# A change to a kernel

A Trainium2 kernel in Tile. Each change is traced through the code before it is run; then its result is given, and at the end why.

## The inputs

From the reference program:

~~~python
kernel_name = 'mk_gnn_resnorm_d1_gnn_r8_859a8e'
_drawn_inputs = setup_inputs
def setup_inputs(seed: int=0):
    np.random.seed(seed)
    _w = jnp.asarray
    def _rec_inputs():
        import jax
        import jax.numpy as jnp
        _gk = jax.random.key(seed)
        x = -0.0003713 + 1 * jax.random.normal(jax.random.fold_in(_gk, 1), (12500, 128), jnp.float32)
        src = jax.random.randint(jax.random.fold_in(_gk, 2), (200000,), 0, 12500, jnp.int32)
        dst = jax.random.randint(jax.random.fold_in(_gk, 3), (200000,), 0, 12500, jnp.int32)
        _o = jnp.argsort(dst, stable=True)
        src = src[_o]
        dst = dst[_o]
        edge_type_8 = jax.random.randint(jax.random.fold_in(_gk, 12), (200000,), 0, 8, jnp.int32)
        return (x, src, dst, edge_type_8)
    x, src, dst, edge_type_8 = _rec_inputs()
    def _L0_gnn_setup():
        import jax, jax.numpy as jnp
        import numpy as np
        N_NODES = 12500
        N_EDGES = 200000
        HIDDEN = 128
        N_REL = 8
        N_BASES = 8
        N_LAYERS = 2
        def _rgcn_conv(x, src, dst, et, basis, comp, root, bias):
            W = jnp.einsum('rb,bio->rio', comp, basis)
            xw = jnp.einsum('ni,rio->nro', x, W)
            msgs = xw[src, et]
            seg = dst * N_REL + et
            summed = jax.ops.segment_sum(msgs, seg, num_segments=N_NODES * N_REL)
            cnt = jax.ops.segment_sum(jnp.ones((msgs.shape[0],), x.dtype), seg, num_segments=N_NODES * N_REL)
            mean = summed / jnp.maximum(cnt, 1.0)[:, None]
            agg = mean.reshape(N_NODES, N_REL, HIDDEN).sum(axis=1)
            return agg + x @ root + bias
        key = jax.random.key(seed)
        ks = jax.random.split(key, 8)
        x = jax.random.normal(ks[0], (N_NODES, HIDDEN), dtype=jnp.float32)
        edge_index = jax.random.randint(ks[1], (2, N_EDGES), 0, N_NODES, dtype=jnp.int64)
        edge_type = jax.random.randint(ks[2], (N_EDGES,), 0, N_REL, dtype=jnp.int64)
        s = 1.0 / np.sqrt(HIDDEN)
        basis = jax.random.normal(ks[3], (N_LAYERS, N_BASES, HIDDEN, HIDDEN), dtype=jnp.float32) * s
        comp = jax.random.normal(ks[4], (N_LAYERS, N_REL, N_BASES), dtype=jnp.float32) * (1.0 / np.sqrt(N_BASES))
        root = jax.random.normal(ks[5], (N_LAYERS, HIDDEN, HIDDEN), dtype=jnp.float32) * s
        bias = jnp.zeros((N_LAYERS, HIDDEN), dtype=jnp.float32)
        return {'x': x, 'edge_index': edge_index, 'edge_type': edge_type, 'basis': basis, 'comp': comp, 'root': root, 'bias': bias}
    _L0_gnn_all = _L0_gnn_setup()
    _L0_gnn_in = {k: v for k, v in _L0_gnn_all.items() if k in ('basis', 'comp', 'root', 'bias')}
    del _L0_gnn_all
    return {'x': x, 'src': src, 'dst': dst, 'edge_type_8': edge_type_8, 'L0_gnn_basis': _L0_gnn_in['basis'], 'L0_gnn_comp': _L0_gnn_in['comp'], 'L0_gnn_root': _L0_gnn_in['root'], 'L0_gnn_bias': _L0_gnn_in['bias']}
def setup_inputs(seed=0):
    import zlib
    import numpy as np
    out = dict(_drawn_inputs(seed))
    spreads = {'L0_gnn_bias': (0.0, 0.1)}
    factors = {}
    for name, (base, spread) in spreads.items():
        noise = np.random.default_rng([zlib.crc32(name.encode()), seed]).standard_normal(out[name].shape)
        drawn = base * np.exp(spread * noise) if base else spread * noise
        out[name] = jnp.asarray(drawn.astype(out[name].dtype))
    for name, factor in factors.items():
        out[name] = (out[name] * factor).astype(out[name].dtype)
    return out
~~~

## The kernel

This version passes the check below. Parts that the changes do not touch are left out, as marked.

~~~python
from contextlib import ExitStack
import concourse.bass as bass
import concourse.tile as tile
from concourse import mybir
from concourse.masks import make_identity
from concourse._compat import with_exitstack
F32 = mybir.dt.float32
F16 = mybir.dt.float16
I32 = mybir.dt.int32
BF16 = mybir.dt.bfloat16
AF = mybir.ActivationFunctionType
ALU = mybir.AluOpType
# ... lines 13 to 29 left out
):
    nc = tc.nc
    P = 128
# ... lines 33 to 77 left out
    nc.gpsimd.iota(jmp, pattern=[[1, P]], base=0, channel_multiplier=-1)
# ... lines 79 to 81 left out
    nc.gpsimd.iota(lo_io, pattern=[[1, P]], base=0, channel_multiplier=0,
                   allow_small_or_imprecise_dtypes=True)
    hk_io = const.tile([P, NT * R], F16, name="hk_io")
    nc.gpsimd.iota(hk_io, pattern=[[1, NT * R]], base=0, channel_multiplier=0,
                   allow_small_or_imprecise_dtypes=True)
    spare = const.tile([P, 1], F32, name="spare")
    nc.gpsimd.iota(spare, pattern=[[0, 1]], base=SPARE, channel_multiplier=1,
# ... lines 89 to 266 left out
class Plan:
    def __init__(self, tc, lanes):
        nc = tc.nc
        self.engines = {"PE": nc.tensor, "ACT": nc.scalar, "DVE": nc.vector, "POOL": nc.gpsimd, "SP": nc.sync}
        self.sems = {e: tc.alloc_semaphore(f"s_{e}") for e in self.engines}
        self.lanes = {}
        for kind, n in lanes.items():
            for i in range(n):
                self.sems[kind, i] = tc.alloc_semaphore(f"s_{kind}{i}")
            self.lanes[kind] = [n, 0]
        self.ops = []
        self.count = {p: 0 for p in self.sems}
        self.writer, self.readers = {}, {}
        self.known = {e: {} for e in self.engines}
        self.signals = {e: set() for e in self.engines}
        self.lazy = False
    def mark(self, eng):
        self.signals[eng].add(self.count[eng])
    def add(self, eng, emit, reads=(), writes=(), lane=None, n=1, after=()):
        raw, war = {}, {}
        writes = list(writes) + [c for c in reads if c[0] in self.banks]
        def need(d, op):
            proc, at = self.ops[op][0:2]
            d[proc] = max(d.get(proc, 0), at)
        me = len(self.ops)
        for c in (*reads, *after):
            if c in self.writer:
                need(raw, self.writer[c])
        for c in writes:
            if c in self.writer:
                need(raw, self.writer[c])
            for op in self.readers.get(c, ()):
                need(war, op)
        for c in reads:
            self.readers.setdefault(c, []).append(me)
        for c in writes:
            self.writer[c] = me
            self.readers[c] = []
        if lane is not None:
            k, i = self.lanes[lane]
            proc = (lane, i)
            self.lanes[lane][1] = (i + 1) % k
            if self.count[proc]:
                need(war, self.last[proc])
            step = 16 * n
        else:
            proc, step = eng, 1
            if eng == "PE":
                raw.pop(eng, None)
                war.pop(eng, None)
        known = self.known[eng]
        waits = {}
        for d, exact in ((raw, True), (war, False)):
            for p, at in d.items():
                if known.get(p, 0) >= at or waits.get(p, 0) >= at:
                    continue
                if p in self.signals and (self.lazy or not exact):
                    later = [a for a in self.signals[p] if a >= at]
                    at = min(later) if later else at
                waits[p] = max(at, waits.get(p, 0))
        for p in list(waits):
            for o in waits:
                if o != p and self.seen[o, waits[o]].get(p, 0) >= waits[p]:
                    del waits[p]
                    break
        for p, at in waits.items():
            if p in self.signals:
                self.signals[p].add(at)
            for o, a in self.seen[p, at].items():
                known[o] = max(known.get(o, 0), a)
            known[p] = max(known.get(p, 0), at)
        self.count[proc] += step
        at = self.count[proc]
        self.seen[proc, at] = dict(known)
        if lane is not None:
            self.last[proc] = me
        self.ops.append((proc, at, eng, emit, waits))
    seen = None
    last = None
    banks = ("ps", "py", "po", "pt", "ct")
    def emit(self):
        value = {e: {a: i + 1 for i, a in enumerate(sorted(s))} for e, s in self.signals.items()}
        end = max(i for i, op in enumerate(self.ops) if op[2] == "SP")
        for i, (proc, at, eng, emit, waits) in enumerate(self.ops):
            if i == end:
                self.landed(False)
            for p, a in sorted(waits.items(), key=str):
                self.engines[eng].wait_ge(self.sems[p], value[p][a] if p in value else a)
            ins = emit()
            if proc != eng:
                for x in ins if isinstance(ins, list) else [ins]:
                    x.then_inc(self.sems[proc], 16)
            elif at in value[eng]:
                ins.then_inc(self.sems[eng], 1)
    def landed(self, stores):
        for p in self.last:
            if (p[0] in ("hw", "aq")) == stores:
                self.engines["SP"].wait_ge(self.sems[p], self.count[p])
class Ring:
    def __init__(self, pool, n, shape, dtype, name):
        self.name, self.at = name, 0
        self.tiles = n if pool is None else [pool.tile(shape, dtype, name=f"{name}{i}") for i in range(n)]
    def take(self):
        i = self.at
        self.at = (i + 1) % len(self.tiles)
        return self.tiles[i], (self.name, i)
@with_exitstack
def ordered_path(
    ctx: ExitStack,
    tc: tile.TileContext,
    bad: bass.AP,
    x: bass.AP,
    src: bass.AP,
    dst: bass.AP,
    et: bass.AP,
    basis: bass.AP,
    comp: bass.AP,
    root: bass.AP,
    bias: bass.AP,
    out: bass.AP,
):
    nc = tc.nc
    P = 128
    N, D = x.shape
    E = src.shape[0]
    L, NB = basis.shape[0], basis.shape[1]
    R = comp.shape[1]
    NT = (N + P - 1) // P
    K = P // R
    T = -(-E // P)
    LAST = E - (T - 1) * P
    B = -(-T // P)
    BF = T // P
    TL = T - BF * P
    Q = 8
    NQ = -(-T // Q)
    G = 8
    NG = -(-T // G)
    GB = P // G
    HALO = 48
    C = P + 2 * HALO
    W = P + HALO
    S4 = 4
    AHEAD = 5
    CLOSE = 2
    LATE = 6
    H = R // 2
    S = 8
    GN = P * S
    NX = -(-N // GN)
    HA = 24
    FIRST = 10
    TABLE = 50
    SOLO = 50
    FLAG = 100
    SOON = 16
    DONE = NT - 4
    FULL = NQ - 4
    BT = 4
    CAP = 32
    NW = 40
    BU = P // CAP
    NTL = -(-NT // BU)
    TU = 4
    NU = -(-NTL // TU)
# ... lines 432 to 438 stand in the diff
    ROUTED = list(range(FROM + 10 * EVERY // NU + 2, 192, EVERY))
    NR = len(ROUTED)
    SORT = 96
    assert D == P and R * K == P and B == BF + 1 and 1 < TL and LAST < P and BF % 4 == 0 and Q == G and N % 2 == 0
    assert ROUTED[-1] < NQ - 4 and LATER % TURN == 0 and SORT + 2 * NR + 2 < NG - 16
    main = slice(HALO, HALO + P)
    const = ctx.enter_context(tc.tile_pool(name="const", bufs=1))
    dram = ctx.enter_context(tc.tile_pool(name="dram", bufs=1, space=DRAM))
    psum = ctx.enter_context(tc.tile_pool(name="psum", bufs=1, space=PSUM))
    def keep(shape, dtype, name):
        return const.tile(shape, dtype, name=name)
    y_d = dram.tile([N * R, D], F32, name="y_d")
    w_d = dram.tile([L, R * D, D], F32, name="w_d")
    idx = keep([P, B * P], I32, "idx")
    idy = keep([P, B * P], I32, "idy")
    kr = keep([P, B * P], F32, "kr")
    w = keep([P, B * P], F32, "w")
    near = keep([P, B * P], F32, "near")
    pos = keep([P, B, 2 * R], F32, "pos")
    w_sb = keep([P, L, R + 1, D], F32, "w_sb")
    bias_t = keep([P, L], F32, "bias_t")
    eps = keep([P, 1], F32, "eps")
    ones = keep([P, 1], F32, "ones")
    ident = keep([P, P], F32, "ident")
    id_h = keep([P, P], F16, "id_h")
    jmp = keep([P, P], I32, "jmp")
    iota_f = keep([P, 2 * P], F32, "iota_f")
    part = keep([P, 1], I32, "part")
    over = {}
    at = HA * P
    def early(n, dtype, name, cells):
        nonlocal at
        over[name] = (at, at + n, cells)
        at += n
        return lambda arena: arena[:, over[name][0]:over[name][1]].bitcast(dtype)
    eq_f = [early(S4 * 4 * C // 2, F16, f"eq{i}", [("eq", i, s) for s in range(S4)]) for i in range(2)]
    low_f = early(4 * C, I32, "low", ["low"])
    key_f = early(4 * C // 2, F16, "key", ["key"])
    b_f = early(L * NB * D, F32, "b_sb", [("b_sb", l) for l in range(L)])
    src_f = early(B * P, I32, "src_i", [("src", b) for b in range(B)] + [("src", BF, 1), ("pad", "src")])
    tu_f = [early(4 * P, F32, f"tu{i}", [("tu", i)] + [("tu", i, b) for b in range(4)]) for i in range(3)]
    dx_f = early(B * C, I32, "dx", [("dx", b) for b in range(B)] + [("dx", 0, n) for n in (1, 2, 3)]
                 + [("dx", BF, 1), ("pad", "dx")])
    ex_f = early(B * C, I32, "ex", [("ex", b) for b in range(B)] + [("ex", 0, n) for n in (1, 2, 3)]
                 + [("ex", BF, 1), ("pad", "ex")])
    arena = keep([P, max(at, NT * P)], F32, "arena")
    hT = arena[:, :NT * P]
    dx, ex = (f(arena).rearrange("p (b c) -> p b c", b=B) for f in (dx_f, ex_f))
    src_i = src_f(arena).rearrange("p (b c) -> p b c", b=B)
    b_sb = b_f(arena).rearrange("p (l c) -> p l c", l=L)
    key = key_f(arena).rearrange("p (b c) -> p b c", b=4)
    low = low_f(arena).rearrange("p (b c) -> p b c", b=4)
    turns = Ring(None, [f(arena).rearrange("p (b c) -> p b c", b=4) for f in tu_f], None, None, "tu")
    eqs = Ring(None, [f(arena).rearrange("p (s b c) -> p s b c", s=S4, b=4) for f in eq_f], None, None, "eq")
    def h_cells(j):
        return [("h", j)] + [c for a, b, cells in over.values() if a < (j + 1) * P and b > j * P for c in cells]
    room = [NT * P]
    room_c = [c for a, b, cells in over.values() if b > NT * P for c in cells]
    def later_on(n):
        room[0] += n
        assert room[0] <= at
        return arena[:, room[0] - n:room[0]]
    free_at = max(b for n, (a, b, _) in over.items() if n.startswith("tu"))
    free_c = [c for a, b, cells in over.values() if b > free_at for c in cells]
    sort_from, sort_c = free_at, []
    def part_of(n, *cell):
        nonlocal free_at
        free_at += n
        assert free_at <= at
        sort_c.append(cell)
        return arena[:, free_at - n:free_at], cell
    NV = NR * Q
    grp_b = part_of(NV, "grp")
    val_b = part_of(NV * 3 // 2, "val")
    rank_b = part_of(NV, "rank")
    ta_b, tb_b = part_of(NV, "ta"), part_of(NV, "tb")
    oh_b = [part_of(BT * NGR // 2, "oh", i) for i in range(4)]
    v_b = [part_of(BT * 3 * CAP // 2, "v", i) for i in range(4)]
    j_b = part_of(BT * CAP // 2, "j")
    count_b = part_of(BT * NGR, "count")
    lo_b = [part_of(CAP // 2, "lo", i) for i in range(2)]
    sc_b = [part_of(2 * CAP, "sc", i) for i in range(2)]
    tri_b, one_b = part_of(P // 2, "tri"), part_of(P // 2, "one")
    zero_b = part_of(P, "zero")
    which_b = [part_of(2 * NW, "which", i) for i in range(2)]
    room_c += sort_c
    comp_sb = keep([P, L * R * NB], F32, "comp_sb")
    first = keep([P, B], F32, "first")
    mine = keep([P, GB], F32, "mine")
    base = keep([P, B, GB // 2, 2], F32, "base")
    small = {n: keep([P, 1], t, n) for n, t in (
        ("nb_i", I32), ("nb_n", F32), ("p_in", I32), ("p_inf", F32), ("p_g", I32), ("p_gf", F32),
        ("p_r", I32), ("p_rf", F32), ("p_b", I32), ("p_bf", F32))}
    pick = keep([P, NB + K], F32, "pick")
    mix = keep([P, L * R], F32, "mix")
    mixer = keep([P, L * R, K], F32, "mixer")
    sel = keep([P, G, K], F32, "sel")
    spread = keep([P, B, GB], F32, "spread")
    rows_r = Ring(const, AHEAD + 2, [P, Q, D], F32, "rows")
    dm_t = keep([P, 2, Q * 2 * P], F32, "dm")
    sT_r = Ring(const, 2, [P, R, G, K], F32, "sT")
    pl_r = Ring(const, 3, [P, 2 * P], F32, "pl")
    ys_r = Ring(const, 4, [P, D], F32, "ys")
    carry_r = Ring(const, 2, [P, P], F32, "carry")
    id_k = keep([P, P], F32, "id_k")
    id_r = keep([P, P], F32, "id_r")
    nfirst = keep([P, B], F32, "nfirst")
    yr_r = Ring(const, 2, [P, R, D], F32, "y_row")
    xg_r = Ring(const, 2, [P, S, D], F32, "x_g")
    wide_r = Ring(const, 2, [P, GN], F32, "wide")
    st_r = Ring(const, 2, [P, S, nc.vector.BN_STATS_DIM + nc.vector.BN_AGGR_DIM + 1], F32, "st")
    bank = psum.tile([P, 4 * P], I32, name="cols")
    cols = bank[:, :P].bitcast(F16)
    key_p = bank[:, P:P + 2 * W].bitcast(F16).rearrange("p (b c) -> p b c", b=4)
    s_b = [(psum.tile([P, 4, P], F32, name=f"s{i}"), ("ps", i)) for i in range(2)]
    y_full = (psum.tile([P, 4, P], F32, name="y"), ("py", 0))
    y_b = [(y_full[0][:, 0, :], y_full[1])]
    po_b = [(psum.tile([P, 4, P], F32, name=f"po{i}"), ("po", i)) for i in range(2)]
    pt_b = (psum.tile([P, 4, P], F32, name="pt"), ("pt", 0))
    ct_b = (psum.tile([P, 4, P], F32, name="ct"), ("ct", 0))
    y_b.append((ct_b[0][:, 0, :], ct_b[1]))
    fails = keep([P, B + 6], F32, "fails")
    fix = keep([P, 3], F32, "fix")
    fix_i = keep([P, 1], I32, "fix_i")
    real = keep([P, B], F32, "real")
    part_f = keep([P, 1], F32, "part_f")
    span = keep([P, B], F32, "span")
    lsp = keep([P, 2], F32, "lsp")
    off = keep([P, B], F32, "off")
    o2 = keep([P, B], F32, "o2")
    nb_f = keep([1, 1], F32, "nb_f")
    plan = Plan(tc, {"hw": 8, "aq": 4, "gq": 4})
    plan.seen, plan.last = {}, {}
    def vec(emit, reads=(), writes=()):
        plan.add("DVE", emit, reads, writes)
    def act(emit, reads=(), writes=()):
        plan.add("ACT", emit, reads, writes)
    def pe(emit, reads=(), writes=()):
        plan.add("PE", emit, reads, writes)
    def pool(emit, reads=(), writes=()):
        plan.add("POOL", emit, reads, writes)
    def load(out_t, in_t, reads=(), writes=(), q="SP"):
        e = nc.sync if q == "SP" else nc.scalar
        plan.add(q, lambda: e.dma_start(out_t, in_t), reads, writes, lane="hw" if q == "SP" else "aq")
    def copy(out_t, in_t, reads, writes):
        act(lambda: nc.scalar.activation(out_t, in_t, AF.Copy), reads, writes)
    def vcopy(out_t, in_t, reads, writes):
        vec(lambda: nc.vector.tensor_copy(out_t, in_t), reads, writes)
    def in_turn(emits):
        def emit():
            for e in emits:
                last = e()
# ... lines 591 to 596 stand in the diff
    fix_rows, fix_dm = jmp.bitcast(F32), mixer_f
    fix_rows_c, fix_dm_c = ["jmp"], ["mixer"]
    y_done = [("y_d", j) for j in range(NT - 2)] + [("y_d", j, k) for j in (NT - 2, NT - 1) for k in (0, 1)]
    def gather(l, q):
        if q >= NQ or l == 1 and q in ROUTED:
            return
        t, cell = rows_r.take()
        rows_g[l, q] = (t, cell)
        ids = idx if l == 0 else idy
        b = q * Q // P
        reads = [("idy" if l else "idx", b)]
        if l == 0 and q == 0:
            reads = [("idx0", 0), ("idx0", Q // 2)]
        if l == 1 and q == 0:
            reads += y_done[:DONE]
        if l == 1 and q == SOON // Q:
            reads += y_done + ["fix_i"]
        table_t = x if l == 0 else y_d[:DONE * P * R, :] if q < SOON // Q else y_d
        fixes = l == 1 and q == SOON // Q
        def some(i0, i1):
            def emit():
                ins = []
                if fixes:
                    ins.append(nc.gpsimd.indirect_dma_start(
                        out=fix_rows, out_offset=None, in_=y_d,
                        in_offset=bass.IndirectOffsetOnAxis(ap=fix_i[:, 0:1], axis=0)))
                for i in range(i0, i1):
# ... lines 624 to 629 stand in the diff
        after = [("done", l)] if q >= NQ - LATE else []
        if q == NQ - 2:
            for h in range(2):
                plan.add("POOL", some(i0 + h * 4, i0 + h * 4 + 4), reads, [cell + (h,)], lane="gq", n=4, after=after)
        elif l == 1 and q == NQ - 1:
            for i in range(n):
                plan.add("POOL", some(i0 + i, i0 + i + 1), reads, [cell + (i,)], lane="gq", n=1, after=after)
        else:
            plan.add("POOL", some(i0, i0 + n), reads,
                     [cell + (0,), cell + (1,)] + (fix_rows_c if fixes else []), lane="gq",
                     n=n + fixes, after=after)
    def gathers(l, o):
        if o + AHEAD < NQ - LATE:
            gather(l, o + AHEAD)
        elif NQ - LATE <= o + CLOSE < NQ:
            gather(l, o + CLOSE)
        return o + CLOSE == NQ - 1
    def mixers():
        for op, val, a, f in ((ALU.logical_shift_right, 4, "p_b", "p_bf"), (ALU.bitwise_and, K - 1, "p_r", "p_rf")):
            vec(lambda op=op, val=val, a=a: nc.vector.tensor_single_scalar(small[a], part, val, op=op), ["part"], [a])
            vec(lambda a=a, f=f: nc.vector.tensor_copy(small[f], small[a]), [a], [f])
        vec(lambda: nc.vector.tensor_scalar(pick[:, :NB], iota_f[:, :NB], small["p_bf"], None, op0=ALU.is_equal),
            ["iota", "p_bf"], ["pick0"])
        vec(lambda: nc.vector.tensor_scalar(pick[:, NB:NB + K], iota_f[:, :K], small["p_rf"], None, op0=ALU.is_equal),
            ["iota", "p_rf"], ["pick1"])
        c3 = comp_sb.rearrange("p (m b) -> p m b", b=NB)
        vec(lambda: nc.vector.tensor_tensor(c3, c3, pick[:, None, :NB].to_broadcast([P, L * R, NB]), op=ALU.mult),
            ["pick0"], ["comp"])
        vec(lambda: nc.vector.tensor_reduce(mix, c3, axis=AX.X, op=ALU.add), ["comp"], ["mix"])
        vec(lambda: nc.vector.tensor_tensor(mixer, mix.unsqueeze(2).to_broadcast([P, L * R, K]),
                                            pick[:, None, NB:NB + K].to_broadcast([P, L * R, K]), op=ALU.mult),
            ["mix", "pick1"], ["mixer"])
    def weights(l, banks):
        o, oc = yr_r.tiles[l], ("y_row", l)
        of = o.rearrange("p r d -> p (r d)")
        for h in range(2):
            b, bc = banks[h]
            pe(lambda b=b, h=h: nc.tensor.matmul(b.rearrange("p t d -> p (t d)"),
                                                 mixer[:, l * R:(l + 1) * R, :].rearrange("p r k -> p (r k)"),
                                                 b_sb[:, l, h * 4 * P:(h + 1) * 4 * P], start=True, stop=True),
               ["mixer", ("b_sb", l)], [bc])
            copy(of[:, h * 4 * P:(h + 1) * 4 * P], b.rearrange("p t d -> p (t d)"), [bc], [oc + (h,)])
        load(w_d[l].rearrange("(p i) o -> p (i o)", i=R), of, [oc + (0,), oc + (1,)], [("w_d", l)])
        load(w_sb[:, l, :R, :], w_d[l].rearrange("(r i) o -> i r o", r=R), [("w_d", l)], [("w", l, r) for r in range(R)])
    def rows(a, t0, n, c0, c1):
        return bass.AP(tensor=a.tensor, offset=a.offset + t0 * P + c0, ap=[[P, n], [1, c1 - c0]])
    def blocks(a, b0, b1, c0, c1):
        return bass.AP(tensor=a.tensor, offset=a.offset + b0 * P * P + c0,
                       ap=[[P, P], [P * P, b1 - b0], [1, c1 - c0]])
    groups = [(0, 1)] + [(b, min(b + 4, B)) for b in range(1, B, 4)]
    def load_ends(b0, b1):
        for q, a, t, nm in (("ACT", dst, dx, "dx"), ("SP", et, ex, "ex")):
            load(t[:, b0:min(b1, BF), :], blocks(a, b0, min(b1, BF), -HALO, P + HALO), [],
                 [(nm, b) for b in range(b0, min(b1, BF))], q)
            if b1 == B:
                load(t[:TL - 1, BF, :], rows(a, BF * P, TL - 1, -HALO, P + HALO), [("pad", nm)], [(nm, BF)], q)
                load(t[TL - 1:TL, BF, :HALO + LAST], rows(a, T - 1, 1, -HALO, LAST), [("pad", nm)],
                     [(nm, BF, 1)], q)
    def ends(nm, b0, b1):
        return [(nm, b) for b in range(b0, b1)] + ([(nm, BF, 1)] if b1 == B else [])
    def start():
        for q, t in (("SP", 0), ("ACT", Q // 2)):
            load(idx[:, t:t + Q // 2], bass.AP(tensor=src.tensor, offset=src.offset + t * P,
                                               ap=[[1, P], [P, Q // 2], [1, 1]]), [], [("idx0", t)], q)
        load(src_i[:, 0, :], rows(src, 0, P, 0, P), [], [("src", 0)], "ACT")
        pool(lambda: nc.gpsimd.iota(jmp, pattern=[[1, P]], base=0, channel_multiplier=-1), [], ["jmp"])
        pool(lambda: nc.gpsimd.iota(part, pattern=[[0, 1]], base=0, channel_multiplier=1), [], ["part"])
        pool(lambda: nc.gpsimd.iota(iota_f, pattern=[[1, 2 * P]], base=0, channel_multiplier=0,
                                    allow_small_or_imprecise_dtypes=True), [], ["iota"])
        pool(lambda: nc.gpsimd.iota(dx[:, BF, :], pattern=[[1, C]], base=N - (TL - 1) * P - HALO - LAST,
                                    channel_multiplier=P), [], [("pad", "dx")])
        vec(lambda: nc.vector.memset(dx[0:1, 0, :HALO], -1), [], [("dx", 0)])
        vec(lambda: nc.vector.memset(ex[0:1, 0, :HALO], R), [], [("ex", 0)])
        vec(lambda: nc.vector.memset(src_i[:, BF, :], 0), [], [("pad", "src")])
        vec(lambda: nc.vector.memset(ex[:, BF, :], R), [], [("pad", "ex")])
        vec(lambda: nc.vector.tensor_scalar(ident, jmp, 0.0, None, op0=ALU.is_equal), ["jmp"], ["ident"])
        for q, a, t, nm in (("ACT", dst, dx, "dx"), ("SP", et, ex, "ex")):
            load(t[0:1, 0, HALO:], rows(a, 0, 1, 0, P + HALO), [], [(nm, 0, 1)], q)
            load(t[1:113, 0, :], rows(a, 1, 112, -HALO, P + HALO), [], [(nm, 0, 2)], q)
            load(t[113:P, 0, :], rows(a, 113, P - 113, -HALO, P + HALO), [], [(nm, 0, 3)], q)
# ... lines 710 to 724 left out
    def turned(by, dst_t, name, src_t, src_c, b0, b1, skip=0):
# ... lines 726 to 833 left out
    def where():
# ... lines 835 to 850 left out
        for b in range(B):
            vec(lambda b=b: nc.vector.tensor_scalar(base[:, b], iota_f[:, :GB].rearrange("p (a c) -> p a c", c=2),
                                                    64.0, float(b * P * GB // 2 - P), op0=ALU.mult, op1=ALU.add),
                ["iota"], [("base", b)])
        bc = [("base", b) for b in range(B)]
        vec(lambda: nc.vector.tensor_scalar(base[:, :, :, 1], base[:, :, :, 1], 64.0, None, op0=ALU.add), bc, ["base"])
        vec(lambda: nc.vector.tensor_tensor(pos.rearrange("p b g -> p (b g)"), pf,
                                            base.rearrange("p b a c -> p (b a c)"), op=ALU.subtract),
            [pc, "base"] + bc, ["pos"])
# ... lines 860 to 899 left out
    def check_place():
        for emit, r, wr in (
            (lambda: nc.vector.tensor_scalar(real[:, BF:B], part_f, float(TL), None, op0=ALU.is_lt),
             ["part_f"], "real"),
            (lambda: nc.vector.tensor_tensor(spread, base.rearrange("p b a c -> p b (a c)"),
                                             mine[:, None, :].to_broadcast([P, B, GB]), op=ALU.mult),
             ["base", "mine"], "spread"),
# ... lines 907 to 982 left out
    def slot_hots(q):
        t, c = dms2[q] = dm2_r.take()
        o, oc = pl[q] = pl2_r.take()
        i0 = q * Q
        vec(in_turn([lambda i=i: nc.vector.tensor_scalar(
            t[:, i, :], cols[:, :2 * K], kr[:, i0 + i:i0 + i + 1], w[:, i0 + i:i0 + i + 1], op0=ALU.is_equal,
# ... lines 989 to 1090 left out
    def means(o, half=None):
# ... lines 1092 to 1094 left out
        def some(i0, i1):
            def emit():
                for i in range(i0, i1):
# ... lines 1098 to 1133 left out
    def place(g):
# ... lines 1135 to 1149 left out
        def emit():
            ins = nc.tensor.matmul(a, o[:m], t[:m], start=opens, stop=last and not root_in)
            if root_in:
                ins = nc.tensor.matmul(a[:, :rows_of(k)], w_sb[:, 0, R, :], xt, start=False, stop=last)
            return ins
# ... lines 1155 to 1240 left out
    def of_routed(t):
        q0 = ROUTED[0] * Q
        return t[:, q0:q0 + NR * EVERY * Q].rearrange("p (n k) -> p n k", k=EVERY * Q)[:, :, :Q]
    def values():
# ... lines 1245 to 1259 left out
        a, i1, i2 = of_routed(idy), ti, tb
        vec(lambda: nc.vector.tensor_single_scalar(i1, a, 10, op=ALU.logical_shift_right), ids, [ta_b[1]])
        yield vec(lambda: nc.vector.tensor_copy(grp, i1), [ta_b[1]], [grp_b[1]])
        vec(lambda: nc.vector.tensor_single_scalar(i1, a, 3, op=ALU.logical_shift_right), ids, [ta_b[1]])
        vec(lambda: nc.vector.tensor_single_scalar(i1, i1, P - 1, op=ALU.bitwise_and), [], [ta_b[1]])
        yield vec(lambda: nc.vector.tensor_scalar(val[:, :, :, 0], i1, 1.0, None, op0=ALU.add), [ta_b[1]], [val_b[1]])
        vec(lambda: nc.vector.tensor_single_scalar(i1, a, R - 1, op=ALU.bitwise_and), ids, [ta_b[1]])
        yield vec(lambda: nc.vector.tensor_scalar(i2, i1, float(NW), None, op0=ALU.mult), [ta_b[1]], [tb_b[1]])
# ... lines 1268 to 1567 left out
    for t in range(NR * NU + 5):
        steps_of.setdefault(FROM + t * EVERY // NU, []).append(t)
# ... lines 1570 to 1606 left out
    def place_sums(q, k, opens, last):
# ... lines 1608 to 1619 left out
        def emit():
            ins = nc.tensor.matmul(a, o[:m], t[:m], start=opens, stop=last and not root_in and not fixed)
            if fixed:
                ins = nc.tensor.matmul(a, fix_rows, fix_dm, start=False, stop=last and not root_in)
            if root_in:
                ins = nc.tensor.matmul(a[:, :rows_of(k)], w_sb[:, 1, R, :], ht[:, :rows_of(k)], start=False, stop=last)
            return ins
        pe(emit, reads, [ac])
        plan.mark("PE")
    def add_rows(q, k, opens, last, between_last=None):
# ... lines 1630 to 1638 left out
        def some(i0, i1):
            def emit():
                for i in range(i0, i1):
                    ins = nc.tensor.matmul(a, t[:, i, :], d[:, i, :],
# ... lines 1643 to 1645 left out
                return ins
# ... lines 1647 to 1818 left out
    def end():
# ... lines 1820 to 1831 left out
    plan.lazy = True
    for o in range(NG - 3):
# ... lines 1834 to 1851 left out
        if not opened:
            end()
# ... lines 1854 to 1894 left out
    plan.lazy = False
# ... lines 1896 to 1902 left out
    def placed(o):
# ... lines 1904 to 1907 left out
        end()
# ... lines 1909 to 1912 left out
    end()
# ... lines 1914 to 1961 left out
    plan.lazy = True
# ... lines 1963 to 1968 left out
        plan.lazy = not near_end
# ... lines 1970 to 2055 left out
    plan = ordered_path(tc, bad, x, src, dst, et, basis, comp, root, bias, out)
# ... lines 2057 to 2089 left out
~~~

## The check

Each version is built for the chip and then run in the instruction-level simulator with its race detector on. The run must end, and the outputs must be finite and agree with the reference within bounds. A version can fail by a data race, a semaphore race, a deadlock, NaN or inf, wrong values, a read of memory that it has not written, or a refusal by the build. The simulator fills memory that was never written with NaN and refuses most reads of bytes that still belong to an earlier tile. Tile gives a tile its slot at its first write; tiles of one tag take their slots in the order in which the code first writes them, while other ready work may be reordered; a deadlock over slots is found when the kernel is built.

## Change 1, to the kernel above

~~~diff
--- before.py
+++ after.py
@@ -432,7 +432,7 @@
     NGR = NTL * BU
     SEG = R * NW
     BR = 2
-    EVERY = 5
+    EVERY = 8
     TURN = 4
     LATER = NT - 6
     FROM = 1
@@ -591,6 +591,13 @@
             return last
         return emit
     rows_g = {}
+    blank = keep([P, P // 2], F32, "blank").bitcast(mybir.dt.uint8)
+    paused, pauses = tc.alloc_semaphore("s_pause"), [0]
+    def pause():
+        if pauses[0]:
+            nc.gpsimd.wait_ge(paused, pauses[0])
+        nc.gpsimd.memset(blank[:, :256], 0).then_inc(paused, 1)
+        pauses[0] += 1
     def floats(t, n):
         return t[:, n * P:(n + 1) * P]
     mixer_f = mixer.rearrange("p m k -> p (m k)")
@@ -624,6 +631,8 @@
                     ins.append(nc.gpsimd.indirect_dma_start(
                         out=t[:, i - q * Q, :], out_offset=None, in_=table_t,
                         in_offset=bass.IndirectOffsetOnAxis(ap=ids[:, i:i + 1], axis=0)))
+                    if l == 0:
+                        pause()
                 return ins
             return emit
         i0, n = q * Q, in_quad(q)
~~~

### Trace

1. The hunks.
- Hunk 1: `EVERY` goes from 5 to 8. It touches `ROUTED`, `NR`, `NV`, the `part_of` sizes, `of_routed`, the `steps_of` keys, the two asserts and which quads `gather` skips in layer 1.
- Hunk 2: new SBUF tile `blank` in pool `const`, F32 `[128, 64]` viewed as uint8 `[128, 256]`; new semaphore `s_pause`; counter `pauses`; function `pause()`.
- Hunk 3: `pause()` is called after each layer-0 `indirect_dma_start` inside the `emit` of `some`, on GpSimd.

2. Constants. N = 12500, E = 200000, R = 8. NT = 98, T = 1563, B = 13, NQ = NG = 196, NTL = 25, NU = 7. The range start is `1 + 10*8//7 + 2` = 14. `ROUTED` = 14, 22, ..., 190, so NR = 23. Before: start 10, last 190, NR = 37.

3. Asserts. `ROUTED[-1] < NQ - 4`: 190 < 192 holds. `SORT + 2 * NR + 2 < NG - 16`: 144 < 180 holds. NV drops from 296 to 184, so `free_at <= at` is easier to meet, and `NV * 3 // 2` = 276 is exact.

4. Does `of_routed` run past its tile? q0 = 112 and the end is 112 + 23·64 = 1584. `idy` has B·P = 1664 columns, so the slice is inside. The last columns selected are 1520 to 1527, quad 190, below T = 1563.

5. Do routed quads meet the special quads? `q == SOON // Q` is quad 2, and `NQ - 2`, `NQ - 1` are 194 and 195; none is routed. Quad 190 equals `NQ - LATE` and was routed before too. In layer 1 `gather` returns before `rows_r.take()` for 14, 22, ..., 190; quads such as 10 and 15 now take a ring slot. The ring has 7 slots and at most AHEAD + 1 = 6 quads are open, and `Plan.add` puts a wait on earlier readers of the cell.

6. `steps_of`: t runs 0 to 165, key `1 + t*8//7`, giving 1, 2, 3, ..., and 189 at the end. Before, t ran to 263 with last key 188. The start formula keeps the first routed quad two past step 10 (key 12, quad 14; before key 8, quad 10). Routed quad n's step 7n + 10 has key 8n + 12 against quad 8n + 14, the same margin as before (5n + 8 against 5n + 10). The consumers of `steps_of` are left out.

7. `blank`: 64 F32 is 256 bytes a partition, so `blank[:, :256]` covers exactly the uint8 view. A memset in SBUF is legal for GpSimd. Growth is 256 bytes a partition. Nothing printed reads `blank`, so no unwritten read arises.

8. Semaphore `paused`, run by hand. Call 1: no wait, memset, increment to 1. Call 2: `wait_ge(paused, 1)`, memset, value 2. Call 800: wait for 799. Layer 0 gathers T = 1563 columns, so the last call waits for 1562 and leaves 1563. Can a different increment meet a wait? Only these memsets increment it, and memset k+1 is issued behind the wait for k, so exactly k increments can exist at that wait. The starting value and the semaphore's largest value: the Trainium skill does not say; the allocator is the same `tc.alloc_semaphore` that `Plan` uses.

9. Write after write on `blank`. The Trainium skill, "GPSIMD Engine Reference", warns that consecutive Pool instructions are no barrier between Q7 cores, and asks for a wait on the producer's completion semaphore where one reads partitions that a different core wrote in the one before. `nc.gpsimd.wait_ge(paused, pauses[0])` is that wait, and the increment sits on the memset itself, so memset k has landed before memset k+1.

10. Deadlock? Each wait depends on an earlier instruction of the same queue, which itself waits on nothing further. The memset may be blocked by a DVE instruction on the shared port pair, but the Trainium skill, "SBUF — State Buffer", describes that lock as held for one instruction only.

11. Plan bookkeeping. `emit` returns `ins`, which holds only DMAs, so `then_inc(..., 16)` still totals `16 * n`: 128 for a quad of 8, 64 for each half of quad 194, 48 for quad 195. These ops count on lane `gq`, so `count["POOL"]` and the signal values are unchanged. The plan's waits are emitted ahead of `emit()`, so they precede the first DMA as before. The end of the kernel, which would cover the last memset, is left out.

12. Weighing. No printed line shows a fault. The riskiest new access is the repeated memset of `blank`, closed by `nc.gpsimd.wait_ge(paused, pauses[0])`. The remaining doubt lies in the left-out schedule behind `EVERY`, whose printed margins are kept. The version should pass.

Verdict before the run: it passes the check (chance of passing: 82 in 100).

### Result

The version passed the check. It also gave the right result on a Trainium2 chip.

## Why change 1 passed

A near version failed with a semaphore race:

~~~text
SemaphoreRace: Pool (I-263) waits for semaphore $117 s_gq0 >= 16, which can be met by Pool (I-251) (incremented it to 16) and also by Pool (I-260) (incremented it to 64): on hardware the wait may pass after either.
~~~

From that version to this one:

~~~diff
--- before.py
+++ after.py
@@ -353,5 +353,4 @@
             for p, a in sorted(waits.items(), key=str):
                 self.engines[eng].wait_ge(self.sems[p], value[p][a] if p in value else a)
-            self.now = self.sems[proc], at
             ins = emit()
             if proc != eng:
@@ -410,5 +409,4 @@
     S4 = 4
     AHEAD = 5
-    NEAR = 3
     CLOSE = 2
     LATE = 6
@@ -435,5 +433,5 @@
     SEG = R * NW
     BR = 2
-    EVERY = 5
+    EVERY = 8
     TURN = 4
     LATER = NT - 6
@@ -594,4 +592,11 @@
         return emit
     rows_g = {}
+    blank = keep([P, P // 2], F32, "blank").bitcast(mybir.dt.uint8)
+    paused, pauses = tc.alloc_semaphore("s_pause"), [0]
+    def pause():
+        if pauses[0]:
+            nc.gpsimd.wait_ge(paused, pauses[0])
+        nc.gpsimd.memset(blank[:, :256], 0).then_inc(paused, 1)
+        pauses[0] += 1
     def floats(t, n):
         return t[:, n * P:(n + 1) * P]
@@ -619,6 +624,4 @@
             def emit():
                 ins = []
-                sem, end = plan.now
-                base = end - 16 * (i1 - i0 + (fixes and i0 == q * Q))
                 if fixes:
                     ins.append(nc.gpsimd.indirect_dma_start(
@@ -626,9 +629,9 @@
                         in_offset=bass.IndirectOffsetOnAxis(ap=fix_i[:, 0:1], axis=0)))
                 for i in range(i0, i1):
-                    if len(ins) > NEAR:
-                        nc.gpsimd.wait_ge(sem, base + 16 * (len(ins) - NEAR))
                     ins.append(nc.gpsimd.indirect_dma_start(
                         out=t[:, i - q * Q, :], out_offset=None, in_=table_t,
                         in_offset=bass.IndirectOffsetOnAxis(ap=ids[:, i:i + 1], axis=0)))
+                    if l == 0:
+                        pause()
                 return ins
             return emit
~~~

Both versions pace the gathers on GpSimd, and the risk is a wait inside `emit`. In the near version each of the `n` DMAs of a plan op adds 16 to one lane semaphore (`x.then_inc(self.sems[proc], 16)`), and `nc.gpsimd.wait_ge(sem, base + 16 * (len(ins) - NEAR))` waited on part of that total. With `NEAR = 3` and base 0, the first such wait is I-263 on `s_gq0 >= 16`. The message says I-251 (to 16) and I-260 (to 64) can both meet it. The Trainium skill, "DMA: Bandwidth & Descriptors", gives the rule: when DMAs in flight share a semaphore, a later DMA's completions can fill an earlier one's count.

The passing version drops that wait, so `gq` lanes are waited on only at whole-op totals (`step = 16 * n`). Pacing moves to `paused`, which only the memsets increment. `nc.gpsimd.wait_ge(paused, pauses[0])` holds memset k+1 until the value reaches k, so exactly the first k increments meet each wait. The same wait orders the repeated writes of `blank`.

With `EVERY = 8`, `ROUTED` is 14 to 190, NR = 23, both asserts hold (190 < 192, 144 < 180), and `of_routed` ends at column 1584 of 1664.

The trace in hindsight. Steps 8 and 9 decided it: `paused` has one incrementer and each memset waits for the one before. Step 11 showed the `gq` totals unchanged. Step 6 recounts correctly: key 8n + 12 against quad 8n + 14 now and 5n + 8 against 5n + 10 before, a gap of two in both. Steps 5, 6 and 11 rested on left-out lines. The simulator pass and the chip run settle those doubts and the count reaching 1563 for these inputs.

To carry over. When a wait is added between DMAs of one queue, list every increment of its semaphore: a partial count on a semaphore shared by DMAs in flight can be met by different increments. A chain on its own semaphore, with each incrementer issued behind the wait for the one before, cannot.
